# A change to a kernel

A Trainium2 kernel in Tile for eight cores. Each change is traced through the code before it is run; then its result is given, and at the end why.

## The inputs

From the reference program:

~~~python
kernel_name = 'mk_adaln_d2_jaxref_r8_d7e0b1'
~~~

The reference program's inputs, by name, type and shape, before any split over the cores:

~~~text
L0_attn_x: bfloat16 [1, 2048, 128]
L0_attn_W_q: bfloat16 [128, 128]
L0_attn_W_dkv: bfloat16 [128, 32]
L0_attn_W_uk: bfloat16 [32, 128]
L0_attn_W_uv: bfloat16 [32, 128]
L0_attn_W_o: bfloat16 [128, 128]
L0_attn_ln_gamma: bfloat16 [32]
L0_attn_ln_beta: bfloat16 [32]
L0_ffn_Wr: bfloat16 [8, 128]
L0_ffn_W1: bfloat16 [8, 128, 512]
L0_ffn_W2: bfloat16 [8, 512, 128]
L0_c: bfloat16 [1, 128]
L0_wmod: bfloat16 [128, 768]
L1_attn_Wq: bfloat16 [16, 8, 8]
L1_attn_Wk: bfloat16 [16, 8, 8]
L1_attn_Wv: bfloat16 [16, 8, 8]
L1_attn_Wo: bfloat16 [128, 128]
L1_ffn_gate_w: bfloat16 [8, 128]
L1_ffn_expert_gate: bfloat16 [8, 352, 128]
L1_ffn_expert_up: bfloat16 [8, 352, 128]
L1_ffn_expert_down: bfloat16 [8, 128, 352]
L1_ffn_shared_gate: bfloat16 [352, 128]
L1_ffn_shared_up: bfloat16 [352, 128]
L1_ffn_shared_down: bfloat16 [128, 352]
L1_c: bfloat16 [1, 128]
L1_wmod: bfloat16 [128, 768]
~~~

## The kernel

This version passes the check below. Parts that the changes do not touch are left out, as marked.

~~~python
import math
from contextlib import ExitStack, nullcontext
import numpy as np
import concourse.bass as bass
import concourse.tile as tile
from concourse import mybir
FP32 = mybir.dt.float32
FP16 = mybir.dt.float16
BF16 = mybir.dt.bfloat16
U32 = mybir.dt.uint32
I32 = mybir.dt.int32
AF = mybir.ActivationFunctionType
ALU = mybir.AluOpType
AX = mybir.AxisListType
T, D, H, HD, NC = 2048, 128, 16, 8, 8
Q = T // NC
EPS = 1e-5
GROUPS = [list(range(8))]
BIG = -30000.0
ALL = ("core_a", "core_b", "hbm")
def input_shard_spec():
    return {f"L1_ffn_expert_{n}": (ALL, None, None) for n in ("gate", "up", "down")}
def _tables():
# ... lines 24 to 28 left out
    for c in range(NC):
        pos = (8 * np.arange(Q) + c).astype(np.float32)
        for p in range(128):
            d = p % 16
            if d < 8:
                ang = (pos * inv[d % 4]).astype(np.float32)
                rope[c, p, 0] = np.cos(ang) * s4
                rope[c, p, 1] = np.sin(ang) * s4 * (-1.0 if d < 4 else 1.0)
        for k in range(128):
            r, i = k // 16, k % 16
            seg = i + (1 if r > c else 0)
            for g in range(4):
                amask[c, 32 * g + seg, k] = 1.0
        for p in range(128):
            col[c, p, (p // 16) % 2] = 1.0
            col[c, p, 4] = 1.0 if p % 16 == 8 else 0.0
        for c2 in range(NC):
            col[c, :, 8 + c2] = 1.0 if c2 < c else 0.0
            col[c, :, 16 + c2] = 0.0
    bmask = np.zeros((128, 2, 32), np.float16)
    for g in range(4):
        for r in range(17):
            for j in range(16):
                bmask[32 * g + r, 0, j] = BIG if r > j else 0.0
                bmask[32 * g + r, 1, j] = BIG
                bmask[32 * g + r, 1, 16 + j] = BIG if r > j else 0.0
    bd = np.zeros((128, 16), np.float32)
    for p in range(128):
        bd[p, p // 8] = 1.0
    thr = np.tile(512.0 * np.arange(9, dtype=np.float32)[None], (128, 1))
    iota8 = np.tile(np.arange(8, dtype=np.float32)[None], (128, 1))
# ... lines 60 to 62 left out
def kernel(tc, ins, outs):
# ... lines 64 to 71 left out
    V, S, G, PE = nc.vector, nc.scalar, nc.gpsimd, nc.tensor
    pid = nc.sync.partition_id()
    with ExitStack() as st:
        wp = st.enter_context(tc.tile_pool(name="w", bufs=1))
        sp = st.enter_context(tc.tile_pool(name="s", bufs=2))
        def wt(shape, dt, name):
            return wp.tile(shape, dt, name=name)
# ... lines 79 to 118 left out
        for j, pre in ((1, "expert"), (0, "shared")):
            for n in ("gate", "up", "down"):
                src = ins[f"L1_ffn_{pre}_{n}"]
                src = src[0] if j else src[:, :]
                if n == "down":
                    nc.sync.dma_start(out=rdn[:, j], in_=src)
                else:
                    nc.sync.dma_start(out=raw[n][0][:, j], in_=src[0:256, :].rearrange("(c p) d -> p c d", p=128))
                    nc.sync.dma_start(out=raw[n][1][:, j], in_=src[256:352, :])
# ... lines 128 to 144 left out
        def load_ffn0():
            G.tensor_copy(w1[0:1, 0, 0:1], kvf[0:1, 1, 0:1])
            G.tensor_copy(w1[0:1, 4, 0:1], kvf[0:1, 1, 0:1])
            for e in range(0, 8, 2):
                G.tensor_copy(w2[0:1, e, 0, 0:1], kvf[0:1, 1, 0:1])
            for hh in range(2):
                es = slice(4 * hh, 4 * hh + 4)
                nc.sync.dma_start(out=w1[:, es], in_=ins["L0_ffn_W1"][es].rearrange("e d f -> d e f"))
            for hh in range(4):
                es = slice(2 * hh, 2 * hh + 2)
                nc.sync.dma_start(out=w2[:, es], in_=ins["L0_ffn_W2"][es].rearrange("e (c p) d -> p e c d", p=128))
        econst = wt([128, 16], FP32, "econst")
        nhalf = wt([128, 2], FP32, "nhalf")
# ... lines 158 to 162 left out
        junk = wt([128, 2], FP32, "junk")
        bq = wt([128, 128], FP16, "bq")
        ones32 = wt([128, 128], FP32, "ones32")
        m16 = [wt([128, 2, 128], FP16, f"m16_{i}") for i in range(4)]
        vv = wt([128, 16, 16, 9], BF16, "vv")
        pts = [wt([128, 16, 2, Q], BF16, f"pt{i}") for i in range(2)]
        def padded(src, name):
            dst = wt([src.shape[0], 2, 2, 8, 16], BF16, name)
            G.memset(dst[:], 0.0)
            sv = src[:].rearrange("p (f h d) -> p f h d", f=2, h=8)
            G.tensor_copy(dst[:, 0, :, :, 0:8], sv)
            G.tensor_copy(dst[:, 1, :, :, 0:4], sv[:, :, :, 4:8])
            G.tensor_copy(dst[:, 1, :, :, 4:8], sv[:, :, :, 0:4])
            return dst
        def fills_a():
            for i in range(4):
                G.memset(m16[i][:], 0.0)
            G.memset(bq[:], 0.0)
            G.memset(ones32[:], 1.0)
        def fills_b():
            G.tensor_copy(bq[:, 0:16], bm[:, 0, 0:16])
            G.memset(vv[:, :, :, 8:9], 1.0)
            for i in range(2):
                for p in range(8):
                    lo = 128 * (p // 4)
                    if 32 * p > lo:
                        G.memset(pts[i][:, 2 * p : 2 * p + 2, :, lo : 32 * p], 0.0)
        def silu_a(l):
            c32 = sp.tile([128, 4], FP32, name=f"c32{l}")
            V.tensor_copy(c32[:, 0:1], cvec[:, l : l + 1])
            S.activation(c32[:, 1:2], c32[:, 0:1], AF.Exp, scale=-1.0)
            return c32
        def silu_b(l, c32):
            V.tensor_scalar(c32[:, 2:3], c32[:, 1:2], 1.0, None, ALU.add)
            V.reciprocal(c32[:, 3:4], c32[:, 2:3])
            cs = wt([128, 128], FP16, f"cs{l}")
            V.tensor_scalar(cs[:], c32[:, 0:1].to_broadcast([128, 128]), c32[:, 3:4], None, ALU.mult)
            return cs
        def mods_mm(l, cs, pool):
            ps = pool.tile([128, 512], FP32, name="ps_m", tag="misc")
            for j, k in enumerate((0, 1, 3, 4)):
                PE.matmul(ps[:, j : j + 1], wmod[l][:, 128 * k : 128 * k + 128], cs[:, 0:1], start=True, stop=True)
            return ps
        def mods(l, ps):
            mc = wt([128, 4], FP32, f"mc{l}")
            V.tensor_copy(mc[:], ps[:, 0:4])
            V.tensor_scalar(mc[:, 1:4:2], mc[:, 1:4:2], 1.0, None, ALU.add)
            return mc
        def gates_mm(l, cs, pool):
            ps = pool.tile([128, 512], FP32, name="ps_g", tag="misc")
            for j, k in enumerate((2, 5)):
                PE.matmul(ps[:, 128 + 128 * j : 256 + 128 * j], cs[:], wmod[l][:, 128 * k : 128 * k + 128], start=True, stop=True)
            graw = wt([128, 2, 128], FP32, f"graw{l}")
            S.activation(graw[:], ps[:, 128:384].rearrange("p (a b) -> p a b", a=2), AF.Copy)
            return graw
        def gates(l, graw):
            gr = wt([128, 2, 128], FP32, f"gr{l}")
            sg = sp.tile([128, 2, 128], FP32, name="sgn")
            G.tensor_scalar(sg[:], graw[:], 0.0, 2.0, ALU.is_ge, ALU.mult)
            G.tensor_scalar(sg[:], sg[:], -1.0, None, ALU.add)
            ng = sp.tile([128, 2, 128], FP32, name="nabs")
            G.tensor_tensor(ng[:], sg[:], graw[:], ALU.mult)
            G.tensor_scalar(ng[:], ng[:], 0.25, None, ALU.max)
            G.tensor_tensor(gr[:], sg[:], ng[:], ALU.mult)
            woa = wt([128, 128], FP16, f"woa{l}")
            G.tensor_tensor(woa[:], wo[l][:], gr[:, 0], ALU.mult)
            return gr, woa
        def norm(src, name, mid=None):
            n, f = src.shape[1], src.shape[2]
            bs = sp.tile([128, 2, 6], FP32, name="bs")
            mv = sp.tile([128, 2, 2], FP32, name="mv")
            for t in range(n):
                V.bn_stats(bs[:, t], src[:, t])
                V.bn_aggr(mv[:, t], bs[:, t])
            rs = sp.tile([128, 2], FP32, name="rs")
            G.tensor_scalar(rs[:], mv[:, :, 1], EPS, None, ALU.add)
            G.tensor_tensor(rs[:], rs[:], nhalf[:], ALU.pow)
            if mid is not None:
                mid()
            xn = sp.tile([128, n, f], FP32, name=name)
            for t in range(n):
                V.tensor_scalar(xn[:, t], src[:, t], mv[:, t, 0:1], rs[:, t : t + 1], ALU.subtract, ALU.mult)
            return xn
        def ht(xn, mc, j, pool, want32=False, tag1="misc", tag2="misc", hfirst=False, **kw):
            ps = [pool.tile([128, 512], FP32, name="ps_t0", tag=tag1, **(kw if tag1 == tag2 else {})), pool.tile([128, 512], FP32, name="ps_t1", tag=tag2, **kw)]
            h = sp.tile([128, Q], FP16, name="hT")
            h32 = sp.tile([128, Q], FP32, name="hT32") if want32 else None
            half = [slice(128 * t, 128 * t + 128) for t in range(2)]
            for t in range(2):
                PE.transpose(ps[t][:, 0:128], xn[:, t], idf)
            bias, scale = mc[:, j : j + 1], mc[:, j + 1 : j + 2]
            if hfirst:
                for out in (h, h32):
                    S.activation(out[:, half[0]], ps[0][:, 0:128], AF.Identity, bias=bias, scale=scale)
                    V.tensor_scalar(out[:, half[1]], ps[1][:, 0:128], scale, bias, ALU.mult, ALU.add)
            elif want32:
                for t in range(2):
                    S.activation(h[:, half[t]], ps[t][:, 0:128], AF.Identity, bias=bias, scale=scale)
                    V.tensor_scalar(h32[:, half[1 - t]], ps[1 - t][:, 0:128], scale, bias, ALU.mult, ALU.add)
            else:
                S.activation(h[:, half[0]], ps[0][:, 0:128], AF.Identity, bias=bias, scale=scale)
                V.tensor_scalar(h[:, half[1]], ps[1][:, 0:128], scale, bias, ALU.mult, ALU.add)
            return h, h32
        kv = wt([128, 3, 8, Q], FP16, "kv")
        kvf = kv[:].rearrange("p h r f -> p h (r f)")
        def perm(ap):
            return ap.rearrange("p (i b) -> p b i", b=16)
        def unp(ap):
            return ap.rearrange("p (b i) -> p b i", i=16)
        def gather(kmine, vmine):
            with tc.collective(replica_groups=GROUPS, shared_outs=[kv[:]], sems=3) as cc:
                srcs = (kmine[:, 0], vmine[:], kmine[:, 1])
                for sem, slot, src in zip(cc.sems, (0, 2, 1), srcs):
                    cc.remote_dma_broadcast_einops(kv[:, slot], src, remote_sem=sem, repeat="R p f -> S p R f")
                for sem, slot in zip(cc.sems, (0, 2, 1)):
                    cc.wait_inc(sem, 16, acquire=[kv[:, slot]])
        def heat(ps, n):
            for _ in range(n):
                PE.matmul(ps, idb, w1[:, 0, 0:256], start=True, stop=True, skip_group_check=True)
        def attention(qm, woa, xres, xname, sub=False, warm=None):
            with tc.tile_pool(name="ps_s", bufs=3 if sub else 6, space=bass.MemoryType.PSUM) as pss, tc.tile_pool(
                name="ps_a", bufs=1, space=bass.MemoryType.PSUM
            ) as psa:
                acc = psa.tile([128, 2, 16, 9], FP32, name="acc")
                groups = [(f, i, sd) for f in range(2) for sd in range(2) for i in range(2)]
                qe = {}
                def fill(f, sd, unit, q_ap):
                    if sub:
                        ps = pss.tile([128, 2, 512], FP32, name="S")
                        banks = [ps[:, g] for g in range(2)]
                    else:
                        banks = [pss.tile([128, 512], FP32, name="S")[:] for _ in range(2)]
                    views, heads, o = [], [], 0
                    for p in unit:
                        w0 = Q - 32 * p
                        heads.append([b[:, o : o + 2 * w0].rearrange("p (e w) -> p e w", e=2) for b in banks])
                        if sub:
                            views.append(ps[:, :, o : o + 2 * w0].rearrange("p g (e w) -> p g e w", e=2))
                        o += 2 * w0
                    def emit():
                        for k, p in enumerate(unit):
                            for e in range(2):
                                for g in range(2):
                                    rows = slice(64 * sd + 32 * g, 64 * sd + 32 * g + 32)
                                    PE.matmul(
                                        heads[k][g][:, e],
                                        kvf[rows, f, bass.ds(2 * p + e, 128, 16)],
                                        q_ap[rows, 32 * p : Q],
                                        start=(k == 0 and e == 0),
                                        stop=False,
                                        skip_group_check=True,
                                    )
                                yield
                        for k, p in enumerate(unit):
                            for g in range(2):
                                rows = slice(64 * sd + 32 * g, 64 * sd + 32 * g + 32)
                                PE.matmul(heads[k][g][:, :, 0:32], am[rows, :], bm[rows], start=False, stop=True, skip_group_check=True)
                            yield
                    return views if sub else heads, emit()
                def run(*gens):
                    live = list(gens)
                    while live:
                        live = [x for x in live if next(x, 0) is None]
                mxa = {}
                def mfill(n, unit):
                    f, i, sd = groups[n]
                    return fill(f, sd, unit, qm[:, f, i])
                def efill(n, unit):
                    f, i, sd = groups[n]
                    return fill(f, sd, unit, qe[n])
                def mstep(n, unit, views, via_act):
                    if unit[0] == 0:
                        mxa[n] = sp.tile([128, 2, 2, Q], FP16, name="mx")
                    heads = [(p, ps, g) for g in range(2) for p, ps in zip(unit, views)]
                    if via_act:
                        heads = [(p, ps, g) for p, ps in zip(unit, views) for g in range(2)]
                    for p, ps, g in heads:
                        a, ps = mxa[n][:, g, :, 32 * p : Q], ps[g]
                        if p == 0:
                            S.activation(a, ps, AF.Copy)
                            continue
                        if via_act and p < 5:
                            cp = sp.tile([128, 2, Q], FP16, name="mcp", bufs=6)
                            S.activation(cp[:, :, 32 * p : Q], ps, AF.Copy)
                            ps = cp[:, :, 32 * p : Q]
                        V.tensor_tensor(a, ps, a, ALU.max)
                mfs = {}
                def mf_a(n):
                    mfs[n] = mm = sp.tile([128, 2, Q], FP16, name="mm")
                    V.tensor_tensor(mm[:], mxa[n][:, :, 0], mxa[n][:, :, 1], ALU.max)
                def mf_b(n):
                    f, i, sd = groups[n]
                    mm = mfs[n]
                    tp = psa.tile([128, 2, 2, 128], FP16, name="tp")
                    for g in range(2):
                        for t in range(2):
                            PE.transpose(tp[:, t, g], mm[:, g, 128 * t : 128 * t + 128], id16[:])
                    V.tensor_reduce(
                        m16[2 * sd + i][:].rearrange("p t (g c) -> p t g c", g=4)[:, :, 2 * sd : 2 * sd + 2, 16 * i + 8], tp[:], AX.X, ALU.max, negate=True
                    )
                def mf_d(n):
                    f, i, sd = groups[n]
                    tq = psa.tile([128, 2, 2, 128], FP16, name="tp")
                    for t in range(2):
                        PE.transpose(tq[:, 0, t], m16[2 * sd + i][:, t], id16[:])
                    qe[n] = sp.tile([128, Q], FP16, name="qe", bufs=4)
                    V.tensor_tensor(qe[n][:].rearrange("p (t q) -> p t q", t=2), tq[:, 0], qm[:, f, i].rearrange("p (t q) -> p t q", t=2), ALU.add)
                def estep(n, unit, views):
                    sd = groups[n][2]
                    pt = pts[sd if sub else n % 2]
                    if sub:
                        for p, ps in zip(unit, views):
                            S.activation(pt[:, 2 * p : 2 * p + 2, :, 32 * p : Q].rearrange("p e g q -> p g e q"), ps, AF.Exp)
                        return
                    for g in range(2):
                        for p, ps in zip(unit, views):
                            S.activation(pt[:, 2 * p : 2 * p + 2, g, 32 * p : Q], ps[g], AF.Exp)
                def pvstep(n, p):
                    f, i, sd = groups[n]
                    pt = pts[sd if sub else n % 2]
                    for e in range(2):
                        b = 2 * p + e
                        for g in range(2):
                            h = 8 * f + 4 * sd + 2 * g + i
                            for t in range(2):
                                if t == 0 and b >= 8:
                                    continue
                                PE.matmul(
                                    acc[:, t, h],
                                    pt[:, b, g, 128 * t : 128 * t + 128],
                                    vv[:, b, h],
                                    start=(n == 0 and p == 0 and e == 0 and g == 0 and t == 0),
                                    stop=True,
                                    skip_group_check=True,
                                )
                def load_vv(bq):
                    if sub:
                        tp = pss.tile([128, 2, 512], FP32, name="S")[:].rearrange("p a b -> p (a b)").bitcast(FP16)
                    else:
                        tp = pss.tile([128, 512], FP32, name="S")[:].bitcast(FP16)
                    for bb in range(8):
                        PE.transpose(tp[:, 128 * bb : 128 * bb + 128], kvf[:, 2, bass.ds(8 * bq + bb, 128, 16)], id16[:])
                    src, out = tp[:, 0:1024].rearrange("p (b h d) -> p b h d", b=8, h=16), vv[:, 8 * bq : 8 * bq + 8, :, 0:8]
                    if sub:
                        V.tensor_copy(out, src)
                    else:
                        S.activation(out, src, AF.Copy)
                def mfirst(*ns):
                    f, _, sd = groups[ns[0]]
                    ps = pss.tile([128, 2, 512], FP32, name="S")
                    for k, n in enumerate(ns):
                        for t in range(2):
                            for g in range(2):
                                rows = slice(64 * sd + 32 * g, 64 * sd + 32 * g + 32)
                                PE.matmul(
                                    ps[:, g, 256 * k + 128 * t : 256 * k + 128 * t + 128],
                                    qm[rows, f, groups[n][1], 128 * t : 128 * t + 128],
                                    kvf[rows, f, bass.ds(0, 128, 16)],
                                    start=(k == 0 and t == 0),
                                    stop=(t == 1),
                                    skip_group_check=True,
                                )
                    for k, n in enumerate(ns):
                        for g in range(2):
                            rows = slice(64 * sd + 32 * g, 64 * sd + 32 * g + 32)
                            PE.matmul(ps[:, g, 256 * k : 256 * k + 128], bq[rows, :], am[rows, :], start=False, stop=True, skip_group_check=True)
                    for k, n in enumerate(ns):
                        i = groups[n][1]
                        V.tensor_reduce(
                            m16[2 * sd + i][:].rearrange("p t (g c) -> p g t c", g=4)[:, 2 * sd : 2 * sd + 2, :, 16 * i + 8],
                            ps[:, :, 256 * k : 256 * k + 256].rearrange("p g (t k) -> p g t k", t=2),
                            AX.X,
                            ALU.max,
                            negate=True,
                        )
                units = [(0,), (1, 7), (4,), (2, 6), (3, 5)]
                pairs = [[(4 * f + 2 * sd + i, u) for sd in range(2)] for f in range(2) for i in range(2) for u in units]
                def epairs(hooks):
                    for k in range(len(pairs) + 1):
                        if k < len(pairs):
                            fl = [efill(*x) for x in pairs[k]]
                            if k == 0:
                                for _, g in fl:
                                    run(g)
                            else:
                                run(*[g for _, g in fl])
                            for x, (views, _) in zip(pairs[k], fl):
                                estep(*x, views)
                        for fn, ns in hooks.get(k, ()):
                            fn(*ns)
                        if k:
                            for n, u in pairs[k - 1]:
                                for p in u:
                                    pvstep(n, p)
                if sub:
                    with tc.manual_schedule():
                        mfirst(0)
                        mfirst(2)
                        mf_d(0)
                        load_vv(0)
                        mf_d(2)
                        hooks = {1: [(load_vv, (1,))], 2: [(mfirst, (1,))], 3: [(mf_d, (1,)), (mfirst, (3,))], 4: [(mf_d, (3,))]}
                        for at, a, b in ((6, 4, 6), (11, 5, 7)):
                            hooks[at] = [(mfirst, (a,))]
                            hooks[at + 1] = [(mf_d, (a,))]
                            hooks[at + 2] = [(mfirst, (b,))]
                            hooks[at + 3] = [(mf_d, (b,))]
                        epairs(hooks)
                else:
                    lag = 10
                    seq = [(n, u) for n in range(8) for u in units]
                    hooks = {5 * n + k: [(fn, (n,))] for n in range(8) for k, fn in ((4, mf_a), (6, mf_b), (8, mf_d))}
                    with tc.manual_schedule():
                        for ms in range(len(seq) + lag + 1):
                            es = ms - lag
                            domv, doe = ms < len(seq), 0 <= es < len(seq)
                            fills = []
                            if domv:
                                fills.append(mfill(*seq[ms]))
                            if doe:
                                fills.append(efill(*seq[es]))
                            run(*[g for _, g in fills])
                            if domv:
                                mstep(*seq[ms], fills[0][0], ms < lag)
                            if doe:
                                estep(*seq[es], fills[-1][0])
                            for fn, ns in hooks.get(ms, ()):
                                fn(*ns)
                            if ms == lag - 1:
                                load_vv(0)
                                load_vv(1)
                            if es > 0:
                                n, u = seq[es - 1]
                                for p in u:
                                    pvstep(n, p)
                S.activation(junk[:, 0:1], pts[1][:, 10, 0, Q - 1 : Q], warm)
                with tc.manual_schedule():
                    def bank():
                        return pss.tile([128, 2, 512], FP32, name="S")[:, 0] if sub else pss.tile([128, 512], FP32, name="S")[:]
                    hs = bank()[:, 0:256]
                    if sub:
                        okv = sp.tile([128, 2, 2, 16], FP32, name="okv")
                        V.tensor_scalar(okv[:, 0], acc[:, :, :, 8], 1e30, None, ALU.is_le)
                        V.tensor_scalar(okv[:, 1], acc[:, :, :, 8], 1e-25, None, ALU.is_ge)
                        okr = sp.tile([128, 1], FP32, name="okr")
                        V.tensor_reduce(okr[:], okv[:].rearrange("p a t h -> p (a t h)"), AX.X, ALU.min)
                        okp = psa.tile([128, 2, 2, 128], FP16, name="tp")[:].rearrange("p a b c -> p (a b c)").bitcast(FP32)
                        PE.matmul(okp[0:1, 0:1], okr[:], ones32[:, 0:1], start=True, stop=True)
                        V.tensor_copy(okcnt[:], okp[0:1, 0:1])
                    li = sp.tile([128, 2, 16], FP32, name="li")
                    V.reciprocal(li[:], acc[:, :, :, 8])
                    o = sp.tile([128, 2, 16, 8], FP16, name="o")
                    for t in range(2):
                        V.tensor_tensor(o[:, t], acc[:, t, :, 0:8], li[:, t].unsqueeze(2).to_broadcast([128, 16, 8]), ALU.mult)
                    heat(hs, 5)
                    tp = psa.tile([128, 2, 2, 128], FP16, name="tp")
                    for t in range(2):
                        PE.transpose(tp[:, 0, t], o[:, t].rearrange("p h d -> p (h d)"), id16[:])
                    ot = sp.tile([128, 2, 128], FP16, name="ot")
                    V.tensor_copy(ot[:], tp[:, 0])
                    heat(hs, 2)
                    ps = bank()
                    for t in range(2):
                        PE.matmul(ps[:, 128 * t : 128 * t + 128], ot[:, t], woa[:], start=True, stop=True)
                    xo = wt([128, 2, D], FP32, xname)
                    V.tensor_tensor(xo[:], ps[:, 0:Q].rearrange("p (t d) -> p t d", t=2), xres[:], ALU.add)
                return xo
        def mask_q(qr, qm):
            for i in range(2):
                V.tensor_scalar(qm[:, :, i], qr[:], col[:, i : i + 1], None, ALU.mult)
        def top2(lg, name, then=None):
            mx = sp.tile([128, 2, 8], FP32, name="t2v")
            ix = sp.tile([128, 2, 8], U32, name="t2i")
            for t in range(2):
                V.max(mx[:, t], lg[:, t])
            if then is not None:
                then(mx)
            for t in range(2):
                V.max_index(ix[:, t], mx[:, t], lg[:, t])
            ixf = sp.tile([128, 2, 8], FP32, name="t2f")
            V.tensor_copy(ixf[:], ix[:])
            oh = sp.tile([128, 2, 2, 8], FP32, name=name)
            V.tensor_tensor(
                oh[:],
                iota8.unsqueeze(1).unsqueeze(1).to_broadcast([128, 2, 2, 8]),
                ixf[:].rearrange("p t k -> p k t")[:, 0:2].unsqueeze(3).to_broadcast([128, 2, 2, 8]),
                ALU.is_equal,
            )
            return oh, mx
        wsh = wt([128, 3, 384], FP16, "wsh")
        wmy = wt([128, 3, 384], FP16, "wmy")
        wex = wt([128, 8, 3, 384], FP16, "wex")
        def expert_weights(pw, j, dst):
            for k, n in enumerate(("gate", "up")):
                ra, rb = raw[n]
                ps = pw.tile([128, 1024], BF16, name="wtp", tag="wtp")
                for c in range(2):
                    PE.transpose(ps[:, 128 * c : 128 * c + 128], ra[:, j, c], idb)
                PE.transpose(ps[:, 256:352], rb[:, j], idb[0:96, 0:96])
                S.activation(dst[:, k, 0:352], ps[:, 0:352], AF.Copy)
            ps = pw.tile([128, 1024], BF16, name="wtp", tag="wtp")
            for c in range(3):
                w = 128 if c < 2 else 96
                PE.transpose(ps[0:w, 128 * c : 128 * c + 128], rdn[:, j, 128 * c : 128 * c + w], idb)
            S.activation(dst[:, 2, 0:256], ps[:, 0:256], AF.Copy)
            S.activation(dst[0:96, 2, 256:384], ps[0:96, 256:384], AF.Copy)
        def expert_gate(dst, gr):
            for c in range(3):
                w = 128 if c < 2 else 96
                v = dst[0:w, 2, 128 * c : 128 * c + 128]
                G.tensor_tensor(v, v, gr[0:w, 1], ALU.mult)
        with tc.tile_pool(name="pad", bufs=1, space=bass.MemoryType.PSUM) as pad, tc.tile_pool(
            name="ps0", bufs=2, space=bass.MemoryType.PSUM
        ) as p0, tc.manual_schedule():
            pad.tile([128, 4, 512], FP32, name="pad")
            fills_a()
            c32 = [silu_a(0)]
            for dst in (wsh, wmy):
                G.memset(dst[:, 0:2, 352:384], 0.0)
                G.memset(dst[96:128, 2, 256:384], 0.0)
            css, psm, graws = [], [], []
            def mid():
                css.append(silu_b(0, c32[0]))
                psm.append(mods_mm(0, css[0], p0))
                c32.append(silu_a(1))
                graws.append(gates_mm(0, css[0], p0))
            xn = norm(x[:], "xn", mid)
            V.tensor_copy(idb_t[:], idf)
            mc0 = mods(0, psm[0])
            wka = padded(wuk, "wka")
            h, _ = ht(xn, mc0, 0, p0)
            pl = p0.tile([128, 512], FP32, name="pl", tag="misc")
            for t in range(2):
                PE.matmul(pl[:, 32 * t : 32 * t + 32], h[:, 128 * t : 128 * t + 128], wdkv[:], start=True, stop=True)
            lat = sp.tile([128, 2, 32], FP32, name="lat")
            V.tensor_copy(lat[:], pl[:, 0:64].rearrange("p (t f) -> p t f", t=2))
            lng32 = sp.tile([32, 2], FP32, name="lng32")
            def mid2():
                V.tensor_copy(lng32[:], lng[:])
                css.append(silu_b(1, c32[1]))
            latn = norm(lat[:], "latn", mid2)
            wqa = padded(wq, "wqa")
            expert_weights(p0, 1, wmy)
            plt = p0.tile([128, 512], FP32, name="plt", tag="misc")
            for t in range(2):
                PE.transpose(plt[0:32, 128 * t : 128 * t + 128], latn[:, t], idf)
            latT = sp.tile([32, Q], FP16, name="latT")
            V.tensor_scalar(latT[:], plt[0:32, 0:Q], lng32[:, 0:1], lng32[:, 1:2], ALU.mult, ALU.add)
            def rope_proj(wa, src, f, out, addc):
                pk = p0.tile([128, 512], FP32, name="pk", tag="misc")
                for a in range(2):
                    PE.matmul(pk[:, Q * a : Q * a + Q], wa[:, a, f].rearrange("p h d -> p (h d)"), src[:], start=True, stop=True)
                t1 = sp.tile([128, 2, Q], FP32, name="rp1")
                V.tensor_tensor(t1[:], pk[:].rearrange("p (a q) -> p a q", a=2), rope[:], ALU.mult)
                if addc is None:
                    V.tensor_tensor(out, t1[:, 0], t1[:, 1], ALU.add)
                else:
                    V.scalar_tensor_tensor(perm(out), unp(t1[:, 0]), addc, unp(t1[:, 1]), ALU.add, ALU.add)
            kmine = wt([128, 2, Q], FP16, "kmine")
            vmine = wt([128, Q], FP16, "vmine")
            rope_proj(wka, latT, 0, kmine[:, 0], col[:, 4:5])
            pv = p0.tile([128, 512], FP32, name="pv", tag="misc")
            PE.matmul(pv[:, 0:Q], wuv[:], latT[:], start=True, stop=True)
            S.activation(perm(vmine[:]), unp(pv[:, 0:Q]), AF.Copy)
            rope_proj(wka, latT, 1, kmine[:, 1], col[:, 4:5])
            gather(kmine, vmine)
            qr = sp.tile([128, 2, Q], FP16, name="qr")
            qm = wt([128, 2, 2, Q], FP16, "qm")
            for f in range(2):
                rope_proj(wqa, h, f, qr[:, f], None)
                for i in range(2):
                    V.tensor_scalar(qm[:, f, i], qr[:, f], col[:, i : i + 1], None, ALU.mult)
            expert_weights(p0, 0, wsh)
            psm.append(mods_mm(1, css[1], p0))
            graw1 = gates_mm(1, css[1], p0)
            mc1 = mods(1, psm[1])
            fills_b()
            gr1, woa1 = gates(1, graw1)
            expert_gate(wmy, gr1)
            expert_gate(wsh, gr1)
            gr0, woa0 = gates(0, graws[0])
        w2g = wt([128, 8, 4, 128], FP16, "w2g")
        rT = wt([128, 2, 8], FP32, "rT")
        G.tensor_copy(rT[:], rt[:])
        rT0, rT1 = rT[:, 0], rT[:, 1]
        wbd = wt([128, 3, 2, 8, 16], BF16, "wbd")
        G.memset(wbd[:], 0.0)
        for j in range(3):
            for f in range(2):
                G.tensor_tensor(
                    wbd[:, j, f, :, 0:8],
                    wqkv1[:, j].unsqueeze(1).to_broadcast([128, 8, 8]),
                    bd[:, 8 * f : 8 * f + 8].unsqueeze(2).to_broadcast([128, 8, 8]),
                    ALU.mult,
                )
        with tc.collective(replica_groups=GROUPS, shared_outs=[wex[:]], sems=1) as cc:
            cc.remote_dma_broadcast_einops(wex[:], wmy[:], remote_sem=cc.sems[0], repeat="R p k f -> S p R k f")
            cc.wait_inc(cc.sems[0], 16, acquire=[wex[:]])
        load_ffn0()
        wvb = wt([128, 16, 8], BF16, "wvb")
        G.tensor_copy(wvb[:], wbd[:, 2, :, :, 0:8].rearrange("p f h d -> p (f h) d"))
        for e in range(8):
            G.tensor_tensor(w2g[:, e], w2[:, e], gr0[:, 1].unsqueeze(1).to_broadcast([128, 4, 128]), ALU.mult)
        x1 = attention(qm, woa0, x, "x1", warm=AF.Gelu)
        gT = {}
        with tc.tile_pool(name="ps1", bufs=1, space=bass.MemoryType.PSUM) as p1:
            oha = wt([128, 8, 2, 8], FP32, "oha")
            yps = [p1.tile([128, 2, 2, 128], FP32, name=f"yp{j}") for j in range(4)]
            hs = yps[3][:, 0].rearrange("p t d -> p (t d)")
            with tc.manual_schedule():
                xn = norm(x1[:], "xn")
# ... lines 674 to 676 left out
            wgt = sp.tile([128, 2, 2], FP32, name="wgt")
            acts = {}
            def l0_up(e):
                acts[e] = sp.tile([128, 4, Q], BF16, name="act0", bufs=3)
                for cpair in range(2):
                    hp = p1.tile([128, 512], FP32, name="hp", bufs=3)
                    for c2 in range(2):
                        c = 2 * cpair + c2
                        PE.matmul(hp[:, Q * c2 : Q * c2 + Q], w1[:, e, 128 * c : 128 * c + 128], h[:], start=True, stop=True)
                    S.activation(acts[e][:, 2 * cpair : 2 * cpair + 2], hp[:].rearrange("p (c q) -> p c q", c=2), AF.Gelu)
            def l0_down(e):
                for t in range(2):
                    for c in range(4):
                        PE.matmul(
                            yps[e // 2][:, e % 2, t],
                            acts[e][:, c, 128 * t : 128 * t + 128],
                            w2g[:, e, c],
                            start=(e % 2 == 0 and t == 0 and c == 0),
                            stop=(c == 3),
                            skip_group_check=True,
                        )
            def route():
                lgp = p1.tile([128, 512], FP32, name="lgp", tag="misc")
                for t in range(2):
                    PE.matmul(lgp[:, 8 * t : 8 * t + 8], h32[:, 128 * t : 128 * t + 128], rT0, start=True, stop=True)
                lg = sp.tile([128, 2, 8], FP32, name="lg")
                V.tensor_copy(lg[:], lgp[:, 0:16].rearrange("p (t e) -> p t e", t=2))
                oh, mx = top2(lg, "oh0")
                ohs = sp.tile([128, 2, 8], FP32, name="ohs")
# ... lines 706 to 714 left out
                dv = sp.tile([128, 2], FP32, name="dv")
                V.tensor_tensor(dv[:], mx[:, :, 1], mx[:, :, 0], ALU.subtract)
                G.tensor_tensor(dv[:], econst[:, 0:2], dv[:], ALU.pow)
                ds1 = sp.tile([128, 2], FP32, name="ds1")
# ... lines 719 to 722 left out
            def positions(oh):
                tot = sp.tile([128, 2, 8], FP32, name="tot")
                V.tensor_reduce(tot[:], oha[:].rearrange("p r t e -> p t e r"), AX.X, ALU.add)
                les = sp.tile([128, 8, 2, 8], FP32, name="les")
# ... lines 727 to 732 left out
                lsum = sp.tile([128, 2, 8], FP32, name="lsum")
                V.tensor_reduce(lsum[:], les[:].rearrange("p r t e -> p t e r"), AX.X, ALU.add)
                rk = p1.tile([128, 512], FP32, name="rk", tag="misc")
# ... lines 736 to 738 left out
                cn = sp.tile([128, 8, 2], FP32, name="cn")
                V.tensor_copy(cn[:], rk[:, 32:48].rearrange("p (t e) -> p e t", t=2))
                rp = sp.tile([128, 2, 8], FP32, name="rp")
                V.tensor_tensor(rp[:], rk[:, 0:16].rearrange("p (t e) -> p t e", t=2), lsum[:], ALU.add)
                sc = sp.tile([128, 8, 2], FP32, name="scn")
# ... lines 744 to 747 left out
                pm = sp.tile([128, 2, 2, 8], FP32, name="pm")
                V.tensor_tensor(pm[:], rp[:].unsqueeze(1).to_broadcast([128, 2, 2, 8]), oh[:], ALU.mult)
                pos = sp.tile([128, 4], FP32, name="pos")
                V.tensor_reduce(pos[:], pm[:].rearrange("p k t e -> p (k t) e"), AX.X, ALU.add)
                ge = sp.tile([128, 4, 9], FP32, name="ge")
# ... lines 753 to 755 left out
                dd = sp.tile([128, 2, 2, 8], FP32, name="dd")
# ... lines 757 to 759 left out
                cw = sp.tile([128, 2, 8], FP32, name="cw")
# ... lines 761 to 763 left out
            def l0_add(j, cw):
                for e in (2 * j, 2 * j + 1):
                    for t in range(2):
                        V.scalar_tensor_tensor(
                            x2[:, t], yps[j][:, e % 2, t], cw[:, t, e : e + 1], (x1 if e == 0 else x2)[:, t], ALU.mult, ALU.add
                        )
            with tc.manual_schedule():
# ... lines 771 to 785 left out
        with tc.tile_pool(name="ps2", bufs=2, space=bass.MemoryType.PSUM) as p2:
            xn = norm(x2[:], "xn")
            h, _ = ht(xn, mc1, 0, p2)
            pk = p2.tile([128, 512], FP32, name="pk1", tag="misc")
# ... lines 790 to 793 left out
            pv = p2.tile([128, 512], FP32, name="pv1", tag="misc")
# ... lines 795 to 797 left out
            pq = p2.tile([128, 512], FP32, name="pq1", tag="misc")
            for f in range(2):
                PE.matmul(pq[:, Q * f : Q * f + Q], wbd[:, 0, f].rearrange("p h d -> p (h d)"), h[:], start=True, stop=True)
            qr = sp.tile([128, 2, Q], FP16, name="qr")
            S.activation(qr[:], pq[:].rearrange("p (f q) -> p f q", f=2), AF.Copy, scale=8.0**-0.5)
            mask_q(qr, qm)
        fin = wt([128, 2, D], BF16, "fin")
        def tail(sub, xname):
            x3 = attention(qm, woa1, x2, xname, sub=sub, warm=AF.Silu)
            with tc.tile_pool(name="ps3", bufs=1, space=bass.MemoryType.PSUM) as p3:
                with tc.manual_schedule():
                    hs = p3.tile([128, 6, Q], FP32, name="gu", bufs=2)[:, 0]
# ... lines 810 to 813 left out
                lg = sp.tile([128, 2, 8], FP32, name="lg")
                cw = sp.tile([128, 2, 9], FP32, name="cw1")
                ex = sp.tile([128, 2, 8], FP32, name="ex")
                yacc = [None, None]
                acts, ups, sgs = {}, {}, {}
                def weights(e):
                    return wsh[:] if e == 0 else wex[:, e - 1]
                def l1_gate(e):
                    w = weights(e)
                    sgs[e] = sp.tile([128, 3, Q], BF16, name="sg1")
                    gu = p3.tile([128, 6, Q], FP32, name="gu", bufs=2)
                    gp, ups[e] = gu[:, 0:3], gu[:, 3:6]
                    up = ups[e]
                    for k, dst in ((0, gp), (1, up)):
                        for c in range(3):
                            PE.matmul(dst[:, c], w[:, k, 128 * c : 128 * c + 128], h[:], start=True, stop=True, skip_group_check=True)
                    S.activation(sgs[e][:], gp, AF.Silu)
                def l1_mul(e):
                    acts[e] = sp.tile([128, 3, Q], BF16, name="act1", bufs=4)
                    V.tensor_tensor(acts[e][:], ups[e], sgs[e][:], ALU.mult)
                yps = {}
                def l1_down(e):
                    w = weights(e)
                    yps[e] = [p3.tile([128, 512], FP32, name="yp1", bufs=2)[:, 0:128] for _ in range(2)]
# ... lines 838 to 847 left out
                def l1_add(e):
                    for t in range(2):
                        ny = fin[:, t] if e == 8 else sp.tile([128, 128], FP32, name=f"ya{t}")[:]
                        if e == 0:
                            V.tensor_tensor(ny, yps[e][t], x3[:, t], ALU.add)
                        elif t == 1 and e < 7:
                            sc = sp.tile([128, 128], FP32, name="ysc")
                            S.activation(sc[:], yps[e][t], AF.Copy, scale=cw[:, t, e : e + 1])
                            G.tensor_tensor(ny, sc[:], yacc[t], ALU.add)
                        else:
                            V.scalar_tensor_tensor(ny, yps[e][t], cw[:, t, e : e + 1], yacc[t], ALU.mult, ALU.add)
                        yacc[t] = ny
                def logits():
                    lgp = p3.tile([128, 512], FP32, name="lgp", tag="yp1", bufs=2)
                    for t in range(2):
                        PE.matmul(lgp[:, 8 * t : 8 * t + 8], h32[:, 128 * t : 128 * t + 128], rT1, start=True, stop=True)
                    return lgp
                def route_a(lgp):
                    V.tensor_copy(lg[:], lgp[:, 0:16].rearrange("p (t e) -> p t e", t=2))
                    th = sp.tile([128, 2, 8], FP32, name="th")
                    def exps(mx):
                        V.tensor_tensor(ex[:], lg[:], mx[:, :, 0:1].to_broadcast([128, 2, 8]), ALU.subtract)
                        S.activation(th[:], ex[:], AF.Tanh, scale=0.5)
                    oh, _ = top2(lg, "oh1", exps)
                    V.tensor_tensor(oh[:, 0], oh[:, 0], oh[:, 1], ALU.add)
                    return oh, th
                def route_b(oh, th):
                    num = sp.tile([128, 2, 8], FP32, name="num")
# ... lines 876 to 879 left out
                    sm = sp.tile([128, 2], FP32, name="sm")
                    V.tensor_tensor(num[:], oh[:, 0], ex[:], ALU.mult)
                    V.tensor_reduce(sm[:], ex[:], AX.X, ALU.add)
                    tw = sp.tile([128, 2], FP32, name="tw")
# ... lines 884 to 919 left out
~~~

## The check

Each version is built for the chip and then run in the instruction-level simulator with its race detector on. The run must end, and the outputs must be finite and agree with the reference within bounds. A version can fail by a data race, a semaphore race, a deadlock, NaN or inf, wrong values, a read of memory that it has not written, or a refusal by the build. The simulator fills memory that was never written with NaN and refuses most reads of bytes that still belong to an earlier tile. Tile gives a tile its slot at its first write; tiles of one tag take their slots in the order in which the code first writes them, while other ready work may be reordered; a deadlock over slots is found when the kernel is built.

## Change 1, to the kernel above

~~~diff
--- before.py
+++ after.py
@@ -339,7 +339,10 @@
                     for p, ps, g in heads:
                         a, ps = mxa[n][:, g, :, 32 * p : Q], ps[g]
                         if p == 0:
-                            S.activation(a, ps, AF.Copy)
+                            if via_act or g == 0:
+                                S.activation(a, ps, AF.Copy)
+                            else:
+                                V.tensor_copy(a, ps)
                             continue
                         if via_act and p < 5:
                             cp = sp.tile([128, 2, Q], FP16, name="mcp", bufs=6)
@@ -403,7 +406,7 @@
                     for bb in range(8):
                         PE.transpose(tp[:, 128 * bb : 128 * bb + 128], kvf[:, 2, bass.ds(8 * bq + bb, 128, 16)], id16[:])
                     src, out = tp[:, 0:1024].rearrange("p (b h d) -> p b h d", b=8, h=16), vv[:, 8 * bq : 8 * bq + 8, :, 0:8]
-                    if sub:
+                    if sub or bq:
                         V.tensor_copy(out, src)
                     else:
                         S.activation(out, src, AF.Copy)
@@ -473,6 +476,7 @@
                     seq = [(n, u) for n in range(8) for u in units]
                     hooks = {5 * n + k: [(fn, (n,))] for n in range(8) for k, fn in ((4, mf_a), (6, mf_b), (8, mf_d))}
                     with tc.manual_schedule():
+                        npv = 0
                         for ms in range(len(seq) + lag + 1):
                             es = ms - lag
                             domv, doe = ms < len(seq), 0 <= es < len(seq)
@@ -488,11 +492,13 @@
                                 estep(*seq[es], fills[-1][0])
                             for fn, ns in hooks.get(ms, ()):
                                 fn(*ns)
+                            if ms == lag - 4:
+                                load_vv(0)
                             if ms == lag - 1:
-                                load_vv(0)
                                 load_vv(1)
-                            if es > 0:
-                                n, u = seq[es - 1]
+                            while npv < (es - 1 if es < len(seq) else es):
+                                n, u = seq[npv]
+                                npv += 1
                                 for p in u:
                                     pvstep(n, p)
                 S.activation(junk[:, 0:1], pts[1][:, 10, 0, Q - 1 : Q], warm)
~~~

### Trace

1. The hunks, in the diff's order.
- Hunk 1, `mstep`: for p == 0, the g == 1 half of `mx` is written by `V.tensor_copy` instead of `S.activation` once `via_act` is false. It touches the second "S" bank of the unit and `mxa[n][:, 1]`.
- Hunk 2, `load_vv`: with `sub` false and bq == 1, the copy from the bitcast "S" tile to `vv[:, 8:16, :, 0:8]` moves from ScalarE to VectorE.
- Hunk 3: a counter `npv = 0`.
- Hunk 4: `load_vv(0)` moves from ms = 9 to ms = 6, and `load_vv(1)` stays at ms = 9. The `pvstep` calls move to a `while` loop that lags one further unit and drains at the end. They touch `pts`, `vv` and the `acc` bank.

2. Hunk 1, operands. For unit (0,), `w0 = Q - 32 * p` is 256, so each head is `b[:, 0:512]` viewed as [128, 2, 256] FP32, exactly one bank. The target `mxa[n][:, g, :, 0:256]` is [128, 2, 256] FP16 in SBUF. VectorE may read PSUM and write SBUF. The Trainium skill's PSUM page allows one PSUM tensor input per VectorE instruction, and this copy has one. The 2-byte restriction concerns writes into PSUM, and this write goes to SBUF.

3. Hunk 1, bank conflict. Could ScalarE reading g = 0 and VectorE reading g = 1 at the same moment hit one bank? The skill's PSUM page says that two engines on one bank and quadrant collide even when both only read. With `sub` false, `banks = [pss.tile([128, 512], FP32, name="S")[:] for _ in range(2)]` makes two tiles of 2048 bytes per partition. That is a whole bank each, so the two reads are in different banks.

4. Hunk 1, which bytes of `mx` are written before they are read. `via_act` is `ms < lag`, so n = 0 and n = 1 (ms 0..9) keep ScalarE for both halves.
- For n = 2 at ms = 10, ScalarE writes g = 0 and VectorE writes g = 1, both full width.
- At ms = 11, unit (1, 7) runs `V.tensor_tensor(a, ps, a, ALU.max)` on columns 32.. and 224.. of both halves.
- The g = 0 maximum depends on ScalarE's write, a cross-engine dependency on a pool tile that Tile tracks. The g = 1 maximum now depends on an earlier VectorE write, and the skill's VectorE page warns that the pipeline flush alone does not make such a read safe. The tile is a `sp.tile`, so Tile records that read-after-write and emits the wait.

All 256 columns of both halves are covered, as before.

5. Hunk 1, reuse of the `mx` slot. The "mx" tag has two slots. The tile of n + 2 is first written at ms = 5n + 10, and the last read of tile n is `mf_a(n)` at ms = 5n + 4, earlier in VectorE's order. The first write is still ScalarE's g = 0 copy, so slots are taken in the same order, and the second writer follows in the code.

6. Hunk 1, values. Both engines convert FP32 to FP16. The maxima only supply a shift, negated into `m16` and added to the query, with the same shift in the numerator and in column 8 of `acc`. A rounding difference would cancel in the division.

7. Hunk 2, operands. The source is `tp[:, 0:1024]`, FP16 in one 2 KiB bank, shaped [128, 8, 16, 8]. The target is BF16 SBUF with rows of nine elements, of which eight are written. The PSUM page lets VectorE read any dtype at its element alignment. Column 8 comes from `G.memset(vv[:, :, :, 8:9], 1.0)` in `fills_b`, which neither hunk moves.

8. Hunk 4, `load_vv(0)` at ms = 6. Are V's bytes in `kvf[:, 2]` there by then?
- The gather waits in `for sem, slot in zip(cc.sems, (0, 2, 1))` with `acquire=[kv[:, slot]]`, and it stands before attention in the code.
- The transposes read `kvf[:, 2, ...]` of the same tile, so they are ordered behind that acquire. An earlier place in PE's queue only makes PE wait sooner.
- This core's sends that precede layer 0's attention, including the `wex` broadcast, need nothing from it, so an early PE wait cannot hold up a peer.

9. Hunk 4, slots of "S" around ms = 6. Iterations 0..6 have taken 14 tiles, two each, since `doe` is false before ms = 10. The `load_vv(0)` tile is the 15th of six slots and has a slot once the first nine tiles are released; the 9th belongs to ms = 4.
- The readers of that tile are ms = 4's `mstep` copies and maxima, earlier on ScalarE and VectorE. None waits for PE work behind `load_vv(0)`.
- At ms = 9 the `load_vv(1)` tile is the 22nd (20 fill tiles, then `load_vv(0)`'s). It has a slot once the first 16 are released; the 16th is the first of ms = 7, whose readers are earlier too.
- From ms = 10 to ms = 39 each trip takes four. At ms = 10 the tiles are 23..26 and have slots once the tiles up to the 20th are released, all read by ms = 9 or sooner.

Every dependency points backward in program order, so no slot cycle arises. PSUM still holds six banks of "S", one of `acc` (1152 bytes) and one of `tp` (1024 bytes), which is eight.

10. Hunk 4, the hooks on the same trips. Keys are 5n + 4, 5n + 6 and 5n + 8, with residues 4, 1 and 3, so no key overwrites another. At ms = 6 `mf_b(0)` runs, then `load_vv(0)`; they use `tp` and "S", different banks. At ms = 9 `mf_a(1)` precedes `load_vv(1)`.

11. Hunk 4, the PV counter by hand. `len(seq)` is 40 and ms ends at 50.
- ms < 10: es is negative, so the bound is below zero and nothing runs.
- es = 0 and es = 1: bounds −1 and 0, nothing.
- es = 2: bound 1, so seq[0] runs; its `estep` was at es = 0.
- es = 20: bound 19, so seq[18] runs.
- es = 39: bound 38, so seq[37] runs.
- es = 40: the bound switches to 40, and seq[38] and seq[39] run.

Each unit runs exactly once, so no PV contribution is lost or doubled.

12. Does the longer lag let exponentials overwrite `pts` before PV reads it? `pt` is `pts[n % 2]`. The last unit of n, seq[5n + 4], is consumed at es = 5n + 6, and `estep` of n + 2 begins at es = 5n + 10. The read precedes the overwrite by four trips, and Tile tracks the buffer. The zero areas from `fills_b` lie outside the written columns.

13. The start flag of `acc`. `start=(n == 0 and p == 0 and e == 0 and g == 0 and t == 0)` is met by the first matmul of seq[0], still the first in the bank. It clears the bits of the whole bank; later matmuls overwrite where bits are clear and add where they are set, as the PSUM page states. All of `acc` is complete after es = 40, before `V.reciprocal(li[:], acc[:, :, :, 8])`, which depends on PE's writes.

14. Later uses. The `sub` path calls neither `mstep` nor the loop, and `sub or bq` is true for it as before. The left-out part of `tail` calls attention again; a non-sub call there follows the same trips, with `vv` overwritten only after the earlier PV reads that Tile records.

15. Weighing. No step found a fault. The riskiest new access is VectorE's read of the g = 1 bank beside ScalarE's read of g = 0. It is closed by the two separate `pss.tile([128, 512], FP32, name="S")` tiles. The PV drain is closed by `es - 1 if es < len(seq) else es`. The forecast is that the version passes.

Verdict before the run: it passes the check (chance of passing: 93 in 100).

### Result

The version passed the check.

## Why change 1 passed

A near version read memory that it had not written, or went out of bounds:

~~~text
concourse.bass_interp.WorkerFailure: Worker process crashed during simulation: 1 (exit code 1), 2 (exit code 1), 3 (exit code 1), 4 (exit code 1), 5 (exit code 1), 6 (exit code 1), 8 (exit code 1)
Worker 1 raised RuntimeError: Attempt to read data for sbuf tensor pt0_176 (id: 44) accessed memory that's uninitialized
(The other workers' errors are in this exception's `raised`, and on stderr.)
~~~

From that version to this one:

~~~diff
--- before.py
+++ after.py
@@ -497,5 +497,5 @@
                             if ms == lag - 1:
                                 load_vv(1)
-                            while npv < min(es - 1 if doe else es + 2, len(seq)):
+                            while npv < (es - 1 if es < len(seq) else es):
                                 n, u = seq[npv]
                                 npv += 1
~~~

The place most easily broken is the start of the PV loop, where the bound must not admit a unit before its exponentials exist. `pvstep` reads `pts`, and `estep` first writes it at es = 0 (ms = 10).

In `while npv < (es - 1 if es < len(seq) else es)` every negative es gives a bound below zero. es = 0 and 1 give −1 and 0, and seq[0] runs at es = 2. At es = 40 the bound is 40, so seq[38] and seq[39] drain.

The near version wrote `min(es - 1 if doe else es + 2, len(seq))`. `doe` is `0 <= es < len(seq)`, so it is false before the loop's exponentials as well as after them. At ms = 9, es = −1 gives `es + 2` = 1, and `pvstep(0, 0)` reads `pts[0]`. No `estep` has written it, and `fills_b` zeroes nothing for p = 0. The message names `pt0_176` as uninitialized, which fits that read. The rule comes from the message and the check: the simulator refuses most reads of bytes never written, this matmul's read of `pts[0]` among them. Testing `es < len(seq)` keeps the lag before the first unit too.

On a chip. No chip run of this version is shown, and a pass in the simulator leaves that open.

The trace in hindsight. Step 11 decided it: it ran the bound for negative es, for es = 0, 1 and 2, a middle trip, and for es = 39 and 40; the near version fails on a negative es, at es = −1. Recounted: seq[37] at es = 39, then seq[38] and seq[39] at es = 40. Step 12's margin also holds: seq[5n + 4] is consumed at es = 5n + 6, and `estep` of n + 2 begins at es = 5n + 10. The pass settles the slot order of step 9, at the build, and, for the simulator, the mixed ScalarE and VectorE reads of steps 3 and 4. Step 14 places the second attention call in the left-out part of `tail`, but that call, `x3 = attention(qm, woa1, x2, xname, sub=sub, warm=AF.Silu)`, is printed; what is not printed is where `tail` is called and with which `sub`.

To carry over. When a change gives a software-pipelined consumer its own counter and a separate drain bound, evaluate that bound on the trips before the producer's first write as well as on the last ones, since a flag such as `doe` can be false at both ends.
